# A change to a kernel

A Trainium2 kernel in Tile for eight cores. Each change is traced through the code before it is run; then its result is given, and at the end why.

## The inputs

From the reference program:

~~~python
kernel_name = 'mk_prb_d2_jaxref_r8_932597'
~~~

The reference program's inputs, by name, type and shape, before any split over the cores:

~~~text
L0_attn_x: bfloat16 [2, 1024, 512]
L0_attn_Wq: bfloat16 [512, 512]
L0_attn_bq: bfloat16 [512]
L0_attn_Wk: bfloat16 [512, 16]
L0_attn_bk: bfloat16 [16]
L0_attn_Wv: bfloat16 [512, 16]
L0_attn_bv: bfloat16 [16]
L0_attn_Wo: bfloat16 [512, 512]
L0_attn_bo: bfloat16 [512]
L0_ffn_w_gate_up: bfloat16 [2752, 512]
L0_ffn_w_down: bfloat16 [512, 1376]
L1_attn_Wq: bfloat16 [512, 512]
L1_attn_Wk: bfloat16 [512, 128]
L1_attn_Wv: bfloat16 [512, 128]
L1_attn_Wo: bfloat16 [512, 512]
L1_ffn_W_base: bfloat16 [512, 512]
L1_ffn_b_base: bfloat16 [512]
L1_ffn_W_router: bfloat16 [8, 512]
L1_ffn_lora_A: bfloat16 [8, 16, 512]
L1_ffn_lora_B: bfloat16 [8, 512, 16]
~~~

## The kernel

This version passes the check below.

~~~python
import numpy as np
from concourse import bass, mybir
BF = mybir.dt.bfloat16
F32 = mybir.dt.float32
U32 = mybir.dt.uint32
ACT = mybir.ActivationFunctionType
OP = mybir.AluOpType
EPS = 1e-5
WGU = 4 * 344
WMI = 4 * 81
WDN = 12 * 64
WLB = 64
WTOT = WGU + WMI + WDN + WLB
OM = WGU
OD = WGU + WMI
OL = WGU + WMI + WDN
KV0 = 256 + 34
KV1 = 128 + 136
def input_shard_spec():
    s = ("core_a", "core_b", "hbm")
    return {
        "L0_ffn_w_gate_up": (s, None),
        "L0_ffn_w_down": (s, None),
        "L1_ffn_W_base": (s, None),
        "L1_ffn_W_router": (s, None),
        "L1_ffn_lora_A": (s, None, None),
        "L1_ffn_lora_B": (None, s, None),
    }
def _rope_tables():
    inv = 1.0 / 10000.0 ** (np.arange(0, 16, 2, dtype=np.float32) / np.float32(16))
    ang = np.arange(1024, dtype=np.float32)[:, None] * inv[None, :].astype(np.float32)
    cos, sin = np.cos(ang).astype(np.float32), np.sin(ang).astype(np.float32)
    r = np.arange(128)
    pair = (r % 16) // 2
    c = cos[:, pair].T
    s = sin[:, pair].T * np.where(r % 2 == 0, -1.0, 1.0)[:, None]
    both = np.stack([c, s]).astype(np.float32)
    return np.ascontiguousarray(both.reshape(2, 128, 8, 128).transpose(2, 1, 0, 3))
def _perm():
    p = np.zeros((128, 128), np.float32)
    r = np.arange(128)
    p[r, r ^ 1] = 1.0
    return p
def _core_table():
    t = np.zeros((8, 128, 8), np.float32)
    r = np.arange(128)
    for pid in range(8):
        j = pid % 4
        for k in range(1, 4):
            t[pid, :, k - 1] = 1.0 if (j + k) % 4 > j else 0.0
            t[pid, :, k + 2] = 1.0 - t[pid, 0, k - 1]
        t[pid, :, 6] = (r // 16) % 2 == 0
        t[pid, :, 7] = (r // 16) % 2 == 1
    return t
def kernel(tc, ins, outs):
    nc = tc.nc
    out = outs[0]
    groups = [list(range(8))]
    x = ins["L0_attn_x"][:].rearrange("b n d -> (b n) d")
    from contextlib import ExitStack
    with ExitStack() as es:
        pool = es.enter_context(tc.sbuf_pool(name="main", bufs=1))
        work = es.enter_context(tc.sbuf_pool(name="work", bufs=2))
        ppool = es.enter_context(tc.sbuf_pool(name="probs", bufs=5))
        psS3 = es.enter_context(tc.psum_pool(name="psS3", bufs=1))
        psS2 = es.enter_context(tc.psum_pool(name="psS2", bufs=1))
        psA = es.enter_context(tc.psum_pool(name="psA", bufs=1))
        psM = es.enter_context(tc.psum_pool(name="psM", bufs=2))
        def T(name, shape, dt=BF):
            return pool.tile(list(shape), dt, name=name)
        rope_d = nc.inline_tensor(_rope_tables(), name="rope_tab")
        core_d = nc.inline_tensor(_core_table(), name="core_tab")
        perm_d = nc.inline_tensor(_perm(), name="perm_tab")
        every_kv0 = T("every_kv0", [128, 8, KV0])
        every_w = T("every_w", [128, 8, WTOT])
        every_kv1 = T("every_kv1", [128, 2, 8, KV1])
        every_yB = T("every_yB", [128, 8, 512])
        every_yA = T("every_yA", [128, 2, 8, 256])
        cc = es.enter_context(
            tc.collective(
                replica_groups=groups,
                shared_outs=[every_kv0[:], every_w[:], every_kv1[:], every_yB[:], every_yA[:]],
                sems=7,
            )
        )
        sems = cc.sems
        def bcast(k, dst, src):
            cc.remote_dma_broadcast_einops(dst, src, remote_sem=sems[k], repeat="R p f -> S p R f")
            cc.wait_inc(sems[k], 16, acquire=[dst])
        ps = nc.sync.partition_id()
        offB = nc.sync.snap((ps + (ps & 4)) * 128)
        offA = nc.sync.snap(((ps & 4) * 2 + (7 - (ps & 3))) * 128)
        cB = nc.sync.snap(ps & 3)
        cA = nc.sync.snap(7 - (ps & 3))
        offs = [offB, offA]
        xs = [T("xB", [128, 512]), T("xA", [128, 512])]
        for c in range(2):
            nc.sync.dma_start(out=xs[c][:], in_=x[bass.ds(offs[c], 128), :])
        def ld(name, shape, src, eng=None, dt=BF):
            t = T(name, shape, dt)
            (eng or nc.sync).dma_start(out=t[:], in_=src)
            return t
        def row(name, src, n, eng=None):
            return ld(name, [128, n], src[:].unsqueeze(0).to_broadcast([128, n]), eng)
        wk = ld("wk", [128, 4, 16], ins["L0_attn_Wk"][:].rearrange("(k p) n -> p k n", p=128), nc.scalar)
        bk = row("bk", ins["L0_attn_bk"], 16, nc.scalar)
        wq = ld("wq", [128, 4, 512], ins["L0_attn_Wq"][:].rearrange("(k p) n -> p k n", p=128), nc.scalar)
        wv = ld("wv", [128, 4, 16], ins["L0_attn_Wv"][:].rearrange("(k p) n -> p k n", p=128), nc.scalar)
        bv = row("bv", ins["L0_attn_bv"], 16, nc.scalar)
        bq = row("bq", ins["L0_attn_bq"], 512, nc.scalar)
        ctab = T("ctab", [128, 8], F32)
        nc.sync.dma_start(out=ctab[:], in_=core_d[bass.ds(ps, 1), :, :].rearrange("o p f -> p (o f)"))
        st_gu = T("st_gu", [128, 3, 512])
        gu = ins["L0_ffn_w_gate_up"]
        nc.sync.dma_start(out=st_gu[:, 0:2, :], in_=gu[0:256, :].rearrange("(t p) n -> p t n", p=128))
        nc.sync.dma_start(out=st_gu[0:88, 2, :], in_=gu[256:344, :])
        st_m = T("st_m", [81, 512])
        nc.sync.dma_start(out=st_m[0:64, :], in_=ins["L1_ffn_W_base"][:])
        nc.sync.dma_start(out=st_m[64:80, :], in_=ins["L1_ffn_lora_A"][:].rearrange("e r d -> (e r) d"))
        nc.sync.dma_start(out=st_m[80:81, :], in_=ins["L1_ffn_W_router"][:])
        st_dn = ld("st_dn", [64, 1376], ins["L0_ffn_w_down"][:])
        st_lb = ld("st_lb", [64, 8, 16], ins["L1_ffn_lora_B"][:].rearrange("e o r -> o e r"))
        bo = row("bo", ins["L0_attn_bo"], 512)
        wo0 = T("wo0", [128, 4, 512])
        wo0v = ins["L0_attn_Wo"][:].rearrange("(kb m a d) n -> a kb m d n", kb=2, m=8, a=2)
        for a in range(2):
            for kb in range(2):
                nc.sync.dma_start(out=wo0[:, 2 * a + kb, :], in_=wo0v[a, kb])
        wk1 = ld("wk1", [128, 4, 128], ins["L1_attn_Wk"][:].rearrange("(k p) n -> p k n", p=128))
        wv1 = ld("wv1", [128, 4, 128], ins["L1_attn_Wv"][:].rearrange("(k p) n -> p k n", p=128))
        rope = [T("ropeB", [128, 2, 128], F32), T("ropeA", [128, 2, 128], F32)]
        for c, r in ((0, cB), (1, cA)):
            nc.sync.dma_start(out=rope[c][:], in_=rope_d[bass.ds(r, 1), :, :, :].rearrange("o p t n -> p (o t) n"))
        permf = ld("permf", [128, 128], perm_d[:], dt=F32)
        wq1r = ld("wq1r", [128, 4, 512], ins["L1_attn_Wq"][:].rearrange("(k p) n -> p k n", p=128))
        wo1 = T("wo1", [128, 4, 512])
        wo1v = ins["L1_attn_Wo"][:].rearrange("(i ph q) n -> i q ph n", i=4, ph=4)
        for i in range(4):
            nc.sync.dma_start(out=wo1[32 * i : 32 * i + 32, :, :], in_=wo1v[i])
        bb = row("bb", ins["L1_ffn_b_base"], 512)
        ident = T("ident", [128, 128])
        nc.gpsimd.memset(ident[:], 0.0)
        nc.gpsimd.affine_select(
            out=ident[:], in_=ident[:], pattern=[[-1, 128]], compare_op=OP.not_equal, fill=1.0, base=0, channel_multiplier=1
        )
        tri = T("tri", [128, 128])
        nc.gpsimd.memset(tri[:], 1.0)
        nc.gpsimd.affine_select(
            out=tri[:], in_=tri[:], pattern=[[1, 128]], compare_op=OP.is_ge, fill=0.0, base=0, channel_multiplier=-1
        )
        inv = T("inv", [128, 128])
        nc.vector.memset(inv[:], 1.0 / 128.0)
        mhalf = T("mhalf", [128, 1], F32)
        nc.vector.memset(mhalf[:], -0.5)
        iota8 = T("iota8", [128, 8], F32)
        for e in range(8):
            nc.gpsimd.memset(iota8[:, e : e + 1], float(e))
        kvs0 = T("kvs0", [128, KV0])
        nc.vector.memset(kvs0[:, 256:290], 1.0)
        wkr = T("wkr", [128, 4, 128])
        bkr = T("bkr", [128, 128])
        kv1s = [T("kv1sB", [128, KV1]), T("kv1sA", [128, KV1])]
        for c in range(2):
            nc.gpsimd.memset(kv1s[c][:, 128:264], 1.0)
        wsend = T("wsend", [128, WTOT])
        nc.gpsimd.memset(wsend[:, OD : OD + WDN], 0.0)
        def misc(shape, dt=F32):
            return psM.tile(shape, dt, name="misc")
        def layernorm(src, dst):
            st = work.tile([128, 6], F32, name="bnst")
            nc.vector.bn_stats(st[:], src)
            mv = work.tile([128, 2], F32, name="bnmv")
            nc.vector.bn_aggr(mv[:], st[:])
            ve = work.tile([128, 1], F32, name="bnve")
            nc.vector.tensor_scalar(out=ve[:], in0=mv[:, 1:2], scalar1=EPS, scalar2=None, op0=OP.add)
            rs = work.tile([128, 1], F32, name="bnrs")
            nc.gpsimd.tensor_tensor(out=rs[:], in0=ve[:], in1=mhalf[:], op=OP.pow)
            nc.vector.tensor_scalar(out=dst, in0=src, scalar1=mv[:, 0:1], scalar2=rs[:, 0:1], op0=OP.subtract, op1=OP.mult)
        xnT = T("xnT", [128, 4, 2, 128])
        def ln_T(src, dstT, c):
            xn = work.tile([128, 512], BF, name="xn")
            layernorm(src, xn[:])
            tp = misc([128, 4, 128], BF)
            for k in range(4):
                nc.tensor.transpose(tp[:, k, :], xn[:, 128 * k : 128 * k + 128], ident[:])
            nc.vector.tensor_copy(dstT[:, :, c, :], tp[:])
        Q0 = [T("Q0B", [128, 2, 4, 128]), T("Q0A", [128, 2, 4, 128])]
        kvp = psS2.tile([128, 2, 512], F32, name="s2")
        def k0(c):
            for k in range(4):
                nc.tensor.matmul(kvp[:, c, 0:128], lhsT=wkr[:, k], rhs=xnT[:, k, c], start=(k == 0), stop=False)
            nc.tensor.matmul(kvp[:, c, 0:128], lhsT=bkr[:], rhs=inv[:], start=False, stop=True)
            nc.vector.tensor_copy(kvs0[:, 128 * c : 128 * c + 128], kvp[:, c, 0:128])
        def v0(c):
            for k in range(4):
                nc.tensor.matmul(kvp[:, c, 128:144], lhsT=xnT[:, k, c], rhs=wv[:, k], start=(k == 0), stop=False)
            nc.tensor.matmul(kvp[:, c, 128:144], lhsT=inv[:], rhs=bv[:], start=False, stop=True)
            nc.vector.tensor_copy(kvs0[:, 256 + 17 * c : 272 + 17 * c], kvp[:, c, 128:144])
        def q0_mm(c, qp, ct):
            for k in range(4):
                nc.tensor.matmul(qp[:, ct, :], lhsT=wq[:, k, 128 * ct : 128 * ct + 128], rhs=xnT[:, k, c], start=(k == 0), stop=False)
            nc.tensor.matmul(qp[:, ct, :], lhsT=bq[:, 128 * ct : 128 * ct + 128], rhs=inv[:], start=False, stop=True)
        def q0_ev(c, qp):
            for a in range(2):
                nc.vector.tensor_scalar(
                    out=Q0[c][:, a], in0=qp[:], scalar1=ctab[:, 6 + a : 7 + a], scalar2=None, op0=OP.mult
                )
        nc.vector.tensor_copy(wkr[:].rearrange("p k (r d) -> p k r d", d=16), wk[:].unsqueeze(2).to_broadcast([128, 4, 8, 16]))
        nc.vector.tensor_copy(bkr[:].rearrange("p (r d) -> p r d", d=16), bk[:].unsqueeze(1).to_broadcast([128, 8, 16]))
        ln_T(xs[0][:], xnT, 0)
        k0(0)
        qpB = misc([128, 4, 128])
        for ct in range(4):
            q0_mm(0, qpB, ct)
        ln_T(xs[1][:], xnT, 1)
        q0_ev(0, qpB)
        k0(1)
        for c in range(2):
            v0(c)
        bcast(0, every_kv0[:], kvs0[:])
        def wt_gu(kk):
            box = {}
            def part(kl):
                if kl == 0:
                    box["tp"] = misc([128, 2, 344], BF)
                tp = box["tp"]
                k = 2 * kk + kl
                for t, sz in ((0, 128), (1, 128), (2, 88)):
                    nc.tensor.transpose(
                        tp[:, kl, 128 * t : 128 * t + sz], st_gu[0:sz, t, 128 * k : 128 * k + 128], ident[0:sz, 0:sz]
                    )
                if kl == 1:
                    nc.vector.tensor_copy(wsend[:, 688 * kk : 688 * kk + 688], tp[:].rearrange("p a b -> p (a b)"))
            return [lambda: part(0), lambda: part(1)]
        def wt_m():
            tp = misc([128, 4, 82], BF)
            for k in range(4):
                nc.tensor.transpose(tp[:, k, 0:81], st_m[:, 128 * k : 128 * k + 128], ident[0:81, 0:81])
            nc.vector.tensor_copy(wsend[:, OM : OM + WMI].rearrange("p (k c) -> p k c", k=4), tp[:, :, 0:81])
        def wt_dn():
            box = {}
            def part(h):
                if h == 0:
                    box["tp"] = misc([128, 4, 3, 64], BF)
                tp = box["tp"]
                for r in (2 * h, 2 * h + 1):
                    for t, sz in ((0, 128), (1, 128), (2, 88)):
                        i0 = 344 * r + 128 * t
                        nc.tensor.transpose(tp[0:sz, r, t, :], st_dn[:, i0 : i0 + sz], ident[0:64, 0:64])
                if h == 1:
                    dst = wsend[:, OD : OD + WDN].rearrange("p (r t c) -> p r t c", r=4, t=3)
                    nc.vector.tensor_scalar(out=dst[:, :, 0:2, :], in0=tp[:, :, 0:2, :], scalar1=0.5, scalar2=None, op0=OP.mult)
                    nc.vector.tensor_scalar(out=dst[0:88, :, 2, :], in0=tp[0:88, :, 2, :], scalar1=0.5, scalar2=None, op0=OP.mult)
            return [lambda: part(0), lambda: part(1)]
        def wt_lb():
            tp = misc([128, 64], BF)
            nc.tensor.transpose(tp[:], st_lb[:].rearrange("p e r -> p (e r)"), ident[0:64, 0:64])
            nc.vector.tensor_copy(wsend[:, OL : OL + WLB], tp[:])
        def wt_send():
            bcast(1, every_w[:], wsend[:])
        def gu_w(R, t, sz, k):
            return every_w[:, R, 344 * k + 128 * t : 344 * k + 128 * t + sz]
        def mi_w(k, c0, c1):
            return every_w[:, :, OM + 81 * k + c0 : OM + 81 * k + c1]
        hT = T("hT", [128, 12, 2, 128])
        def ffn_tile(idx):
            R, t = idx // 3, idx % 3
            sz = 88 if t == 2 else 128
            box = {}
            def mm(u):
                fp = box["fp"]
                for k in range(4):
                    nc.tensor.matmul(
                        fp[0:sz, u, :], lhsT=gu_w(R + 4 * u, t, sz, k), rhs=xnT[:, k].rearrange("p c n -> p (c n)"),
                        start=(k == 0), stop=(k == 3),
                    )
            def p0():
                box["fp"] = misc([128, 2, 256])
                mm(0)
                box["th"] = work.tile([128, 256], F32, name="th")
                nc.scalar.activation(box["th"][0:sz], box["fp"][0:sz, 0, :], ACT.Tanh, scale=0.5)
            def p1():
                mm(1)
                fp, th = box["fp"], box["th"]
                t1 = work.tile([128, 256], F32, name="t1")
                nc.vector.scalar_tensor_tensor(out=t1[0:sz], in0=th[0:sz], scalar=1.0, in1=fp[0:sz, 0, :], op0=OP.add, op1=OP.mult)
                nc.vector.tensor_tensor(
                    out=hT[0:sz, idx].rearrange("p c n -> p (c n)"), in0=t1[0:sz], in1=fp[0:sz, 1, :], op=OP.mult
                )
            return [p0, p1]
        okt = T("okt", [128, 12, 16], F32)
        nc.gpsimd.memset(okt[:], 1.0)
        nphase = [0]
        class Stream:
            def __init__(self):
                self.q = []
                self.cols = 0
                self.slot = 0
                self.lag = []
                self.fill = []
                self.ncap = 0
            def cap(self):
                return 1536 if self.ncap % 2 == 0 else 1024
            def add(self, u):
                self.q.append(u)
                self.cols += u["cols"]
                if self.cols >= self.cap():
                    self.emit()
            def emit(self):
                if not self.q:
                    return
                us, n, cap = self.q, self.cols, self.cap()
                self.q, self.cols = [], 0
                if cap == 1536:
                    s = psS3.tile([128, 1536], F32, name="s3")
                else:
                    s = psS2.tile([128, 1024], F32, name="s2")
                self.ncap += 1
                o = 0
                for u in us:
                    i = u["i"]
                    nc.tensor.matmul(
                        s[:, o : o + u["cols"]], lhsT=u["k"]()[32 * i : 32 * i + 32, :], rhs=u["q"]()[32 * i : 32 * i + 32],
                        start=True, stop=True, tile_position=(32 * i, 0),
                    )
                    u["o"] = o
                    o += u["cols"]
                p = ppool.tile([128, 1536], BF, name="p")
                nc.scalar.activation(p[:, 0:n], s[:, 0:n], ACT.Exp, scale=0.25)
                o = 0
                while o < len(us):
                    if us[o].get("mask"):
                        e = o
                        while e < len(us) and us[e].get("mask"):
                            e += 1
                        a0, a1 = us[o]["o"], us[e - 1]["o"] + us[e - 1]["cols"]
                        v = p[:, a0:a1].rearrange("p (c n) -> p c n", n=128)
                        nc.vector.tensor_tensor(
                            out=v, in0=v, in1=tri[:].unsqueeze(1).to_broadcast([128, (a1 - a0) // 128, 128]), op=OP.mult
                        )
                        o = e
                    else:
                        o += 1
                self.lag.append((us, p))
                if len(self.lag) > 1:
                    self.flush()
                self.run_fill()
                self.slot += 1
            def run_fill(self):
                while self.fill and self.fill[0][0] <= self.slot:
                    self.fill.pop(0)[1]()
            def flush(self):
                us, p = self.lag.pop(0)
                for u in us:
                    for acc, sec, v in u["av"]:
                        t = acc.get()
                        acc["left"] -= 1
                        for n in range(u["cols"] // 128):
                            nc.tensor.matmul(
                                t[:, sec + u["h"] + n, :], lhsT=p[:, u["o"] + 128 * n : u["o"] + 128 * n + 128], rhs=v(u["i"], u["a"]),
                                start=(acc["first"] and n == 0), stop=(acc["left"] == 0 and n == u["cols"] // 128 - 1),
                                skip_group_check=True,
                            )
                        acc["first"] = False
                    for acc, sec, v in u["av"]:
                        for (lft, fn) in list(acc["ends"]):
                            if acc["left"] <= lft:
                                acc["ends"].remove((lft, fn))
                                fn(acc.get())
            def drain(self):
                self.emit()
                while self.lag:
                    self.flush()
                while self.fill:
                    self.fill.pop(0)[1]()
        class Acc(dict):
            def __init__(self, left):
                super().__init__(left=left, first=True, ends=[], t=None)
            def get(self):
                if self["t"] is None:
                    self["t"] = psA.tile([128, 16, 17], F32, name="acc")
                return self["t"]
        st = Stream()
        def normalize(acc, dst, ni, ncol):
            nh = ni * ncol
            r = work.tile([128, 16], F32, name="rden")
            nc.vector.reciprocal(r[:, 0:nh], acc[:, :, 16])
            nc.vector.tensor_tensor(
                out=dst, in0=acc[:, :, 0:16].rearrange("p (i c) d -> p i c d", c=ncol),
                in1=r[:, 0:nh].rearrange("p (i c) -> p i c", c=ncol).unsqueeze(3).to_broadcast([128, ni, ncol, 16]), op=OP.mult,
            )
            nc.vector.tensor_tensor(out=okt[:, nphase[0], 0:nh], in0=acc[:, :, 16], in1=r[:, 0:nh], op=OP.max)
            nphase[0] += 1
        kvl0 = T("kvl0", [128, 3, KV0])
        pv = nc.vector.partition_id()
        partner = [None] + [nc.vector.snap((pv & 4) + ((pv + t) & 3)) for t in range(1, 4)]
        def recv_kv0(t):
            nc.vector.tensor_copy(kvl0[:, t - 1, :], every_kv0[:, bass.ds(partner[t], 1), :].rearrange("p o f -> p (o f)"))
        o0 = [T("o0B", [128, 512]), T("o0A", [128, 512])]
        def phase0(c, a, on_end):
            acc = Acc(32)
            def end(t):
                normalize(t, o0[c][:, 256 * a : 256 * a + 256].rearrange("p (c i d) -> p i c d", c=4, i=4), 4, 4)
                on_end(c, a)
            acc["ends"].append((0, end))
            for t in range(4):
                src = kvs0[:] if t == 0 else kvl0[:, t - 1]
                for cc_ in range(2):
                    for i in range(4):
                        st.add({
                            "i": i, "a": a, "cols": 512, "h": 4 * i,
                            "k": lambda src=src, cc_=cc_: src[:, 128 * cc_ : 128 * cc_ + 128],
                            "q": lambda: Q0[c][:, a].rearrange("p c n -> p (c n)"),
                            "av": [(acc, 0, lambda i, a, src=src, cc_=cc_: src[:, 256 + 17 * cc_ : 273 + 17 * cc_])],
                        })
        xn1T = T("xn1T", [128, 4, 2, 128])
        x1 = [T("x1B", [128, 512], F32), T("x1A", [128, 512], F32)]
        Q1 = T("Q1", [128, 2, 2, 4, 128])
        wq1 = T("wq1", [128, 4, 4, 128])
        perm = T("perm", [128, 128])
        zt = [None, None]
        def prep_w1():
            nc.gpsimd.tensor_copy(perm[:], permf[:])
            vq = wq1r[:].rearrange("p k (g c d) -> p k c g d", g=8, c=4)
            for k in range(4):
                for ct in range(4):
                    nc.gpsimd.tensor_copy(wq1[:, k, ct].rearrange("p (g d) -> p g d", g=8), vq[:, k, ct])
        def z_begin(c):
            zt[c] = misc([128, 512])
            nc.tensor.matmul(zt[c][:], lhsT=ident[:], rhs=xs[c][:], start=True, stop=False)
            nc.tensor.matmul(zt[c][:], lhsT=inv[:], rhs=bo[:], start=False, stop=False)
        def z_down(c, r):
            for k in range(3 * r, 3 * r + 3):
                sz = 88 if k % 3 == 2 else 128
                nc.tensor.matmul(
                    zt[c][:], lhsT=hT[0:sz, k, c], rhs=every_w[0:sz, :, OD + 64 * k : OD + 64 * k + 64], start=False, stop=False
                )
        def z_wo(c, a):
            tp = misc([128, 2, 128], BF)
            for k in range(2):
                nc.tensor.transpose(tp[:, k, :], o0[c][:, 256 * a + 128 * k : 256 * a + 128 * k + 128], ident[:])
            oT = work.tile([128, 2, 128], BF, name="oT")
            nc.vector.tensor_copy(oT[:], tp[:])
            for k in range(2):
                nc.tensor.matmul(zt[c][:], lhsT=oT[:, k], rhs=wo0[:, 2 * a + k], start=False, stop=(a == 1 and k == 1))
        def post0_x(c, act):
            ln_T(zt[c][:], xn1T, c)
            if act:
                nc.scalar.activation(x1[c][:], zt[c][:], ACT.Copy)
            else:
                nc.vector.tensor_copy(x1[c][:], zt[c][:])
        def evict(dst, src, act):
            if act:
                nc.scalar.activation(dst, src, ACT.Copy)
            else:
                nc.vector.tensor_copy(dst, src)
        def rope_apply(dst, pa, c, n, act):
            cos = rope[c][:, 0:1, :].to_broadcast([128, n, 128])
            sin = rope[c][:, 1:2, :].to_broadcast([128, n, 128])
            raw = work.tile([128, n, 128], BF, name="rraw")
            evict(raw[:], pa, act)
            t1 = work.tile([128, n, 128], BF, name="rt1")
            nc.vector.tensor_tensor(out=t1[:], in0=pa, in1=cos, op=OP.mult)
            sw = misc([128, n, 128])
            nc.tensor.matmul(sw[:], lhsT=perm[:], rhs=raw[:], start=True, stop=True)
            t2 = work.tile([128, n, 128], BF, name="rt2")
            nc.vector.tensor_tensor(out=t2[:], in0=sw[:], in1=sin, op=OP.mult)
            nc.vector.tensor_tensor(out=dst, in0=t1[:], in1=t2[:], op=OP.add)
        def post0_kv(c, act=False):
            kp = misc([128, 2, 128])
            for k in range(4):
                nc.tensor.matmul(kp[:, 0, :], lhsT=wk1[:, k], rhs=xn1T[:, k, c], start=(k == 0), stop=(k == 3))
            for k in range(4):
                nc.tensor.matmul(kp[:, 1, :], lhsT=xn1T[:, k, c], rhs=wv1[:, k], start=(k == 0), stop=(k == 3))
            nc.vector.tensor_copy(
                kv1s[c][:, 128:264].rearrange("p (g d) -> p g d", d=17)[:, :, 0:16], kp[:, 1].rearrange("p (g d) -> p g d", d=16)
            )
            rope_apply(kv1s[c][:, 0:128].unsqueeze(1), kp[:, 0:1, :], c, 1, act)
            bcast(2 + c, every_kv1[:, c], kv1s[c][:])
        def post0_q(c, h, act=False):
            qp = misc([128, 2, 128])
            for cl in range(2):
                for k in range(4):
                    nc.tensor.matmul(qp[:, cl, :], lhsT=wq1[:, k, 2 * h + cl], rhs=xn1T[:, k, c], start=(k == 0), stop=(k == 3))
            q = work.tile([128, 2, 128], BF, name="q1")
            rope_apply(q[:], qp[:], c, 2, act)
            for a in range(2):
                nc.vector.tensor_scalar(
                    out=Q1[:, c, a, 2 * h : 2 * h + 2], in0=q[:], scalar1=ctab[:, 6 + a : 7 + a], scalar2=None, op0=OP.mult
                )
        z1 = [T("z1B", [128, 512], F32), T("z1A", [128, 512], F32)]
        loraA = T("loraA", [128, 4, 8, 16])
        def prep_lora():
            for k in range(4):
                nc.gpsimd.tensor_copy(loraA[:, k], mi_w(k, 64, 80))
        def ffn1(c):
            lp = misc([128, 8])
            for k in range(4):
                nc.tensor.matmul(lp[:], lhsT=xn1T[:, k, c], rhs=mi_w(k, 80, 81).rearrange("p r o -> p (r o)"), start=(k == 0), stop=(k == 3))
            lg = work.tile([128, 8], F32, name="lg")
            nc.vector.tensor_copy(lg[:], lp[:])
            m8 = work.tile([128, 8], F32, name="m8")
            i8 = work.tile([128, 8], U32, name="i8")
            nc.vector.max_with_indices(m8[:], i8[:], lg[:])
            fi = work.tile([128, 2], F32, name="fi")
            nc.vector.tensor_copy(fi[:], i8[:, 0:2])
            dl = work.tile([128, 1], F32, name="dl")
            nc.vector.tensor_tensor(out=dl[:], in0=m8[:, 1:2], in1=m8[:, 0:1], op=OP.subtract)
            ee = work.tile([128, 1], F32, name="ee")
            nc.scalar.activation(ee[:], dl[:], ACT.Exp)
            den = work.tile([128, 1], F32, name="den")
            nc.vector.tensor_scalar(out=den[:], in0=ee[:], scalar1=1.0, scalar2=0.5, op0=OP.add, op1=OP.mult)
            w0 = work.tile([128, 1], F32, name="w0")
            nc.vector.reciprocal(w0[:], den[:])
            w1 = work.tile([128, 1], F32, name="w1")
            nc.vector.tensor_tensor(out=w1[:], in0=w0[:], in1=ee[:], op=OP.mult)
            s0 = work.tile([128, 8], F32, name="s0")
            nc.vector.tensor_scalar(out=s0[:], in0=iota8[:], scalar1=fi[:, 0:1], scalar2=w0[:, 0:1], op0=OP.is_equal, op1=OP.mult)
            s1 = work.tile([128, 8], F32, name="s1")
            nc.vector.tensor_scalar(out=s1[:], in0=iota8[:], scalar1=fi[:, 1:2], scalar2=w1[:, 0:1], op0=OP.is_equal, op1=OP.mult)
            we = work.tile([128, 8], BF, name="we")
            nc.vector.tensor_tensor(out=we[:], in0=s0[:], in1=s1[:], op=OP.add)
            wr = work.tile([128, 8, 16], BF, name="wr")
            nc.vector.tensor_copy(wr[:], we[:].unsqueeze(2).to_broadcast([128, 8, 16]))
            hp = misc([128, 2, 128])
            nc.tensor.matmul(hp[:, 0, :], lhsT=wr[:].rearrange("p e r -> p (e r)"), rhs=ident[:], start=True, stop=True)
            wT = work.tile([128, 128], F32, name="wT")
            nc.vector.tensor_copy(wT[:], hp[:, 0, :])
            for k in range(4):
                nc.tensor.matmul(hp[:, 1, :], lhsT=loraA[:, k].rearrange("p e r -> p (e r)"), rhs=xn1T[:, k, c], start=(k == 0), stop=(k == 3))
            hs = work.tile([128, 128], BF, name="hs")
            nc.vector.tensor_tensor(out=hs[:], in0=hp[:, 1, :], in1=wT[:], op=OP.mult)
            z = misc([128, 512])
            for k in range(4):
                nc.tensor.matmul(z[:], lhsT=xn1T[:, k, c], rhs=mi_w(k, 0, 64), start=(k == 0), stop=False)
            nc.tensor.matmul(z[:], lhsT=inv[:], rhs=bb[:], start=False, stop=False)
            nc.tensor.matmul(z[:], lhsT=hs[:], rhs=every_w[:, :, OL : OL + 64], start=False, stop=True)
            nc.vector.tensor_tensor(out=z1[c][:], in0=z[:], in1=x1[c][:], op=OP.add)
        isel = [None] + [nc.vector.snap(partner[t] + (8 - (((pv & 3) + t) & 4) * 2)) for t in range(1, 4)]
        qsel = [None] + [nc.vector.snap(1 - ((((pv & 3) + t) & 4) >> 2)) for t in range(1, 4)]
        KVP = T("KVP", [128, 3, KV1])
        KS = T("KS", [128, 3, 128])
        VS = T("VS", [128, 3, 2, 136])
        QS = T("QS", [128, 3, 2, 4, 128])
        ev1 = every_kv1[:].rearrange("p c r f -> p (c r) f")
        def recv_cross(t):
            src = every_kv1[:, 0][:, bass.ds(partner[t], 1), :].rearrange("p o f -> p (o f)")
            nc.vector.tensor_copy(KVP[:, t - 1], src)
        def recv_sel(t):
            src = ev1[:, bass.ds(isel[t], 1), :].rearrange("p o f -> p (o f)")
            nc.vector.tensor_copy(KS[:, t - 1], src[:, 0:128])
            for a in range(2):
                m = ctab[:, t - 1 : t] if a else ctab[:, t + 2 : t + 3]
                nc.vector.tensor_scalar(out=VS[:, t - 1, a], in0=src[:, 128:264], scalar1=m, scalar2=None, op0=OP.mult)
        def recv_q(t):
            nc.vector.tensor_copy(
                QS[:, t - 1].rearrange("p a c n -> p (a c n)"),
                Q1[:, bass.ds(qsel[t], 1)].rearrange("p o a c n -> p (o a c n)"),
            )
        def vg(t):
            return lambda i, a: t[:, 17 * (2 * i + a) : 17 * (2 * i + a) + 17]
        o1 = [T("o1B", [128, 4, 128]), T("o1A", [128, 4, 128])]
        pB = T("pB", [128, 2, 16, 17], F32)
        def diagB(a):
            acc = Acc(4)
            acc["ends"].append((0, lambda t: nc.vector.tensor_copy(pB[:, a], t[:])))
            for i in range(4):
                st.add({
                    "i": i, "a": a, "cols": 512, "h": 4 * i, "mask": True,
                    "k": lambda: kv1s[0][:, 0:128], "q": lambda: Q1[:, 0, a].rearrange("p c n -> p (c n)"),
                    "av": [(acc, 0, vg(kv1s[0][:, 128:264]))],
                })
        def job(kind, t=0):
            if kind == "diagA":
                return kv1s[1][:, 0:128], Q1[:, 1], [(8, vg(kv1s[1][:, 128:264]))], True
            if kind == "own":
                return kv1s[0][:, 0:128], Q1[:, 1], [(8, vg(kv1s[0][:, 128:264]))], False
            if kind == "cross":
                return KVP[:, t - 1, 0:128], Q1[:, 1], [(8, vg(KVP[:, t - 1, 128:264]))], False
            return KS[:, t - 1], QS[:, t - 1], [(0, vg(VS[:, t - 1, 0])), (8, vg(VS[:, t - 1, 1]))], False
        def phase1(ph, order, on_end):
            a, ch = ph // 2, ph % 2
            jobs = [job(*o) for o in order]
            total = sum(4 * len(j[2]) for j in jobs)
            acc = Acc(total)
            seq = [sec for pr in range(0, len(jobs), 2) for _ in range(4) for j in jobs[pr : pr + 2] for sec, _ in j[2]]
            lastB = max(n for n, v in enumerate(seq) if v == 0) + 1
            lastA = max(n for n, v in enumerate(seq) if v == 8) + 1
            def endB(t):
                u = work.tile([128, 8, 17], F32, name="accB")
                nc.vector.tensor_tensor(
                    out=u[:].rearrange("p (i c) d -> p i c d", c=2), in0=t[:, 0:8].rearrange("p (i c) d -> p i c d", c=2),
                    in1=pB[:, a].rearrange("p (i c) d -> p i c d", c=4)[:, :, 2 * ch : 2 * ch + 2, :], op=OP.add,
                )
                normalize(u[:], o1[0][:, ph].rearrange("p (i c d) -> p i c d", i=4, c=2), 4, 2)
                on_end(0, ph)
            def endA(t):
                normalize(t[:, 8:16], o1[1][:, ph].rearrange("p (i c d) -> p i c d", i=4, c=2), 4, 2)
                on_end(1, ph)
            acc["ends"] += [(total - lastB, endB), (total - lastA, endA)]
            for pr in range(0, len(jobs), 2):
                for i in range(4):
                    for ks, q, avs, diag in jobs[pr : pr + 2]:
                        st.add({
                            "i": i, "a": a, "cols": 256, "h": 2 * i, "mask": diag,
                            "k": lambda ks=ks: ks, "q": lambda q=q: q[:, a, 2 * ch : 2 * ch + 2].rearrange("p c n -> p (c n)"),
                            "av": [(acc, sec, v) for sec, v in avs],
                        })
        o1T = [T("o1TB", [128, 4, 128]), T("o1TA", [128, 4, 128])]
        ov = out[:].rearrange("b (k p) n -> b k p n", p=128)
        def o1_T(c, ph):
            tp = misc([128, 128], BF)
            nc.tensor.transpose(tp[:], o1[c][:, ph], ident[:])
            nc.vector.tensor_copy(o1T[c][:, ph], tp[:])
        def wo1_mm(z, c, ph, n0, n1):
            nc.tensor.matmul(z[:, n0:n1], lhsT=o1T[c][:, ph], rhs=wo1[:, ph, n0:n1], start=(ph == 0), stop=(ph == 3), skip_group_check=True)
        zl = [None, None]
        def z1_pre(c):
            zl[c] = misc([128, 512])
            for h in range(1 if c == 0 else 2):
                n0, n1 = (0, 512) if c == 0 else (256 * h, 256 * h + 256)
                for ph in range(3):
                    nc.tensor.matmul(
                        zl[c][:, n0:n1], lhsT=o1T[c][:, ph], rhs=wo1[:, ph, n0:n1],
                        start=(ph == 0 and h == 0), stop=False, skip_group_check=True,
                    )
        def post1(c):
            z = zl[c]
            if c == 0:
                nc.tensor.matmul(z[:], lhsT=o1T[c][:, 3], rhs=wo1[:, 3], start=False, stop=True, skip_group_check=True)
                y = work.tile([128, 512], BF, name="yB")
                nc.vector.tensor_tensor(out=y[:], in0=z[:], in1=z1[c][:], op=OP.add)
                bcast(4, every_yB[:], y[:])
                for b in range(2):
                    nc.sync.dma_start(out=ov[b, 0:4].rearrange("k p n -> p k n"), in_=every_yB[:, 4 * b : 4 * b + 4])
                return
            for h in range(2):
                n0, n1 = 256 * h, 256 * h + 256
                nc.tensor.matmul(z[:, n0:n1], lhsT=o1T[c][:, 3], rhs=wo1[:, 3, n0:n1], start=False, stop=(h == 1), skip_group_check=True)
                y = work.tile([128, 256], BF, name="yA")
                nc.vector.tensor_tensor(out=y[:], in0=z[:, n0:n1], in1=z1[c][:, n0:n1], op=OP.add)
                bcast(5 + h, every_yA[:, h], y[:])
                for r in range(8):
                    eng = nc.sync if r % 2 == 0 else nc.scalar
                    eng.dma_start(out=ov[r // 4, 7 - r % 4][:, n0:n1], in_=every_yA[:, h, r])
        def at(n, f):
            st.fill.append((n, f))
        for t in range(1, 4):
            at(1, lambda t=t: recv_kv0(t))
        n = 1
        for f in wt_gu(0) + wt_gu(1) + [wt_m] + wt_dn() + [wt_lb]:
            at(n, f)
            n += 1
        at(n, wt_send)
        qbox = {}
        def q0A(h):
            if h == 0:
                qbox["q"] = misc([128, 4, 128])
            q0_mm(1, qbox["q"], 2 * h)
            q0_mm(1, qbox["q"], 2 * h + 1)
            if h == 1:
                q0_ev(1, qbox["q"])
        at(10, lambda: q0A(0))
        at(11, lambda: q0A(1))
        at(11, prep_w1)
        n = 13
        for idx in range(12):
            for f in ffn_tile(idx):
                at(n, f)
                n += 1
        at(n, lambda: z_begin(0))
        for r in range(4):
            at(n + r, lambda r=r: z_down(0, r))
        n += 4
        at(n, lambda: z_wo(0, 0))
        at(n + 1, lambda: z_wo(0, 1))
        at(n + 1, lambda: post0_x(0, False))
        at(n + 2, lambda: post0_kv(0))
        at(n + 3, lambda: post0_q(0, 0))
        at(n + 4, lambda: post0_q(0, 1))
        at(n + 4, prep_lora)
        n += 5
        at(n, lambda: z_begin(1))
        for r in range(4):
            at(n + r, lambda r=r: z_down(1, r))
        at(n + 4, lambda: z_wo(1, 0))
        def on_end0(c, a):
            if (c, a) == (1, 1):
                z_wo(1, 1)
                post0_x(1, True)
                post0_q(1, 0, True)
                post0_q(1, 1, True)
                post0_kv(1, True)
                for t in range(1, 4):
                    recv_cross(t)
                for t in range(1, 4):
                    recv_q(t)
                for t in range(1, 4):
                    recv_sel(t)
        for c in range(2):
            for a in range(2):
                phase0(c, a, on_end0)
        diagB(0)
        diagB(1)
        st.emit()
        while st.lag:
            st.flush()
        def on_end1(c, ph):
            o1_T(c, ph)
            if ph == 3:
                post1(c)
        base = st.slot
        at(base + 3, lambda: ffn1(0))
        at(base + 7, lambda: ffn1(1))
        at(base + 20, lambda: z1_pre(0))
        at(base + 24, lambda: z1_pre(1))
        A1 = [("own",)] + [("cross", t) for t in (1, 2, 3)]
        V1 = [("var", t) for t in (1, 2, 3)]
        for ph in range(3):
            phase1(ph, A1 + [("diagA",)] + V1, on_end1)
        phase1(3, V1 + A1 + [("diagA",)], on_end1)
        st.drain()
~~~

## The check

Each version is built for the chip and then run in the instruction-level simulator with its race detector on. The run must end, and the outputs must be finite and agree with the reference within bounds. A version can fail by a data race, a semaphore race, a deadlock, NaN or inf, wrong values, a read of memory that it has not written, or a refusal by the build. The simulator fills memory that was never written with NaN and refuses most reads of bytes that still belong to an earlier tile. Tile gives a tile its slot at its first write; tiles of one tag take their slots in the order in which the code first writes them, while other ready work may be reordered; a deadlock over slots is found when the kernel is built.

## Change 1, to the kernel above

~~~diff
--- before.py
+++ after.py
@@ -150,6 +150,11 @@
         )
         inv = T("inv", [128, 128])
         nc.vector.memset(inv[:], 1.0 / 128.0)
+        warm = T("warm", [128, 512])
+        nc.vector.memset(warm[:], 0.5)
+        wps = psS3.tile([128, 1536], F32, name="s3")
+        for n in range(16):
+            nc.tensor.matmul(wps[:, 512 * (n % 3) : 512 * (n % 3) + 512], lhsT=inv[:], rhs=warm[:], start=True, stop=True)
         mhalf = T("mhalf", [128, 1], F32)
         nc.vector.memset(mhalf[:], -0.5)
         iota8 = T("iota8", [128, 8], F32)
@@ -299,6 +304,7 @@
                 self.lag = []
                 self.fill = []
                 self.ncap = 0
+                self.warm = {}
             def cap(self):
                 return 1536 if self.ncap % 2 == 0 else 1024
             def add(self, u):
@@ -316,6 +322,8 @@
                 else:
                     s = psS2.tile([128, 1024], F32, name="s2")
                 self.ncap += 1
+                for _ in range(self.warm.get(self.slot, 0)):
+                    nc.tensor.matmul(s[:, 0:512], lhsT=inv[:], rhs=warm[:], start=True, stop=True)
                 o = 0
                 for u in us:
                     i = u["i"]
@@ -342,7 +350,7 @@
                     else:
                         o += 1
                 self.lag.append((us, p))
-                if len(self.lag) > 1:
+                if len(self.lag) > 2:
                     self.flush()
                 self.run_fill()
                 self.slot += 1
@@ -419,7 +427,9 @@
         wq1 = T("wq1", [128, 4, 4, 128])
         perm = T("perm", [128, 128])
         zt = [None, None]
+        xbo = T("xbo", [128, 512], F32)
         def prep_w1():
+            nc.gpsimd.tensor_tensor(out=xbo[:], in0=xs[0][:], in1=bo[:], op=OP.add)
             nc.gpsimd.tensor_copy(perm[:], permf[:])
             vq = wq1r[:].rearrange("p k (g c d) -> p k c g d", g=8, c=4)
             for k in range(4):
@@ -427,13 +437,14 @@
                     nc.gpsimd.tensor_copy(wq1[:, k, ct].rearrange("p (g d) -> p g d", g=8), vq[:, k, ct])
         def z_begin(c):
             zt[c] = misc([128, 512])
-            nc.tensor.matmul(zt[c][:], lhsT=ident[:], rhs=xs[c][:], start=True, stop=False)
-            nc.tensor.matmul(zt[c][:], lhsT=inv[:], rhs=bo[:], start=False, stop=False)
+            if c == 1:
+                nc.tensor.matmul(zt[c][:], lhsT=ident[:], rhs=xs[c][:], start=True, stop=False)
+                nc.tensor.matmul(zt[c][:], lhsT=inv[:], rhs=bo[:], start=False, stop=False)
         def z_down(c, r):
             for k in range(3 * r, 3 * r + 3):
                 sz = 88 if k % 3 == 2 else 128
                 nc.tensor.matmul(
-                    zt[c][:], lhsT=hT[0:sz, k, c], rhs=every_w[0:sz, :, OD + 64 * k : OD + 64 * k + 64], start=False, stop=False
+                    zt[c][:], lhsT=hT[0:sz, k, c], rhs=every_w[0:sz, :, OD + 64 * k : OD + 64 * k + 64], start=(c == 0 and k == 0), stop=False
                 )
         def z_wo(c, a):
             tp = misc([128, 2, 128], BF)
@@ -444,11 +455,12 @@
             for k in range(2):
                 nc.tensor.matmul(zt[c][:], lhsT=oT[:, k], rhs=wo0[:, 2 * a + k], start=False, stop=(a == 1 and k == 1))
         def post0_x(c, act):
-            ln_T(zt[c][:], xn1T, c)
             if act:
+                ln_T(zt[c][:], xn1T, c)
                 nc.scalar.activation(x1[c][:], zt[c][:], ACT.Copy)
             else:
-                nc.vector.tensor_copy(x1[c][:], zt[c][:])
+                nc.vector.tensor_tensor(out=x1[c][:], in0=zt[c][:], in1=xbo[:], op=OP.add)
+                ln_T(x1[c][:], xn1T, c)
         def evict(dst, src, act):
             if act:
                 nc.scalar.activation(dst, src, ACT.Copy)
@@ -697,6 +709,10 @@
                     recv_q(t)
                 for t in range(1, 4):
                     recv_sel(t)
+        for n in range(13):
+            st.warm[n] = 1
+        for n in range(54, 90):
+            st.warm[n] = 1
         for c in range(2):
             for a in range(2):
                 phase0(c, a, on_end0)
@@ -707,13 +723,15 @@
             st.flush()
         def on_end1(c, ph):
             o1_T(c, ph)
+            if (c, ph) == (0, 2):
+                z1_pre(0)
             if ph == 3:
                 post1(c)
+                if c == 0:
+                    z1_pre(1)
         base = st.slot
         at(base + 3, lambda: ffn1(0))
         at(base + 7, lambda: ffn1(1))
-        at(base + 20, lambda: z1_pre(0))
-        at(base + 24, lambda: z1_pre(1))
         A1 = [("own",)] + [("cross", t) for t in (1, 2, 3)]
         V1 = [("var", t) for t in (1, 2, 3)]
         for ph in range(3):
~~~

### Trace

1. Diff, in order.
- New `warm` (SBUF [128,512] bf16) and `wps` (tag "s3" of psS3, 3 banks), with 16 matmuls into it.
- `self.warm` dict. `emit` may issue one [128,512] matmul into `s[:, 0:512]` before the score matmuls.
- Flush threshold: `len(self.lag) > 1` becomes `> 2`, touching `p` tiles and `acc` timing.
- New `xbo` (SBUF F32), written on GpSimd in `prep_w1`.
- `z_begin(0)` only names its misc tile; `z_down` gets `start=(c == 0 and k == 0)`.
- `post0_x(0)` adds `xbo` into `x1` and normalizes from `x1`.
- `st.warm` is set for slots 0–12 and 54–89.
- `z1_pre(0)` and `z1_pre(1)` move from fills into `on_end1`.

2. Preamble warm-up. `inv` and `warm` are memset on VectorE before the matmuls read them. Both are bf16, with K=128 and M=128. Targets are columns 0, 512 and 1024 by `n % 3`, the last (n=15) at 0, so each output is exactly one 2 KiB bank. `wps` has no reader; the next "s3" tile comes from `emit` at slot 0, written by the same engine. Nothing holds `wps` past its sixteenth matmul, so that slot comes free.

3. Names. `emit` reads `warm` as a closure of `kernel`, not the attribute; the method skips class scope, so `rhs=warm[:]` is the tile. The count is `self.warm.get(self.slot, 0)`. Reusing `n` does no harm: later `n = 1` and `n = 13` reset it before the `at` calls, and the new loops come after those calls.

4. Does the in-emit warm matmul spoil the scores? It writes `s[:, 0:512]` with start and stop, setting bits on bank 0. The first unit in phase 0 covers 512 columns with `start=True`, which clears the bits and overwrites. In phase 1 units are 256 wide: unit 0 (0:256) and unit 1 (256:512) each start, so both overwrite. Every column read by `s[:, 0:n]` is rewritten, since a batch has at least 512 columns (slot 54 has exactly one unit of 512). No warm value survives.

5. Could the warm matmul and the row-tiled unit collide in bank 0? The Trainium skill's PSUM page warns of TensorE writes from different row tiles to one bank. Warm uses all 128 rows, so it includes row group i of the unit; they are not disjoint row tiles running side by side. The TensorE page states that matmuls start and complete in program order. In phase 1 the two units in a bank come from `for i ... for ks... in jobs[pr : pr + 2]`, hence share i, and capacities of 4 and 6 units keep pairs whole. No concurrent pair of row tiles appears.

6. Lag of 2. Up to three `p` tiles wait before a flush; the pool has `bufs=5`. `psA` has one slot, but flush stays in order and the end callbacks run inside it, so the previous `acc` is read before the next `get()` is written.

7. Do later callbacks miss their fills? Phase 0 has 4×32 units of 512, five per two slots. Index 63 (end of (0,1)) is emitted in slot 25 and flushed at 27; `z_wo(0,1)` runs at 42. Index 95 (end of (1,0)) is emitted in 38 and flushed at 40; `z_wo(1,0)` runs at 50. Index 127 is emitted in slot 50 and flushed at 52. By then `z_begin(1)` (46), `z_down(1,r)` (46–49) and `z_wo(1,0)` have run. diagB begins at slot 51 and needs Q1[:,0] (fills 44, 45) and kv1s[0] (43). The `while st.lag` loop empties everything before phase 1, so KVP, KS, QS and Q1[:,1] exist.

8. `zt[0]`. The first write is now `z_down(0,0)`, k=0, sz=128, 512 columns, start set: the whole bank. k=1..11 and `z_wo` accumulate; stop is at a=1, k=1. The identity and bias matmuls are gone, so x + bo must return elsewhere. `xbo` is `xs[0] + bo`; the removed `inv` product summed 128 rows of bo/128, which is bo. The value is equal and slightly less rounded.

9. `xbo` legality and order. The GpSimd add reads two bf16 SBUF tiles and writes F32 SBUF; no PSUM. It is written at fill 11 and read at fill 42, a data dependency on the tile. VectorE's add takes one PSUM input (`zt`) and one SBUF input. `ln_T(x1[c][:])` comes after `x1` is written, and bn_stats over 512 F32 columns matches the earlier use. For c=1 the old order and path remain.

10. `z1_pre(0)` placement. For ph<3 the order ends with var jobs, whose last unit carries sections 0 and 8: endB fires, then endA. At (0,2) `o1_T(0,2)` runs first, so o1T[0][0..2] exist before `z1_pre(0)` reads them. `z1_pre(1)` runs after `post1(0)` at (0,3); (1,2) finished in the preceding phase, so o1T[1][0..2] exist. In phase 3 section 0 ends in the second job pair, while section 8 ends at diagA, so `z1_pre(1)` precedes `post1(1)`.

11. Could two misc slots deadlock? `zl[0]` holds one from (0,2) to `post1(0)`. In between come only `o1_T(1,2)` and `o1_T(0,3)`, which use the other slot in turn. `ffn1` at base+3 and base+7 precedes them: phase 1 takes about 6.4 slots per phase, so (0,2) falls near base+21. `zl[1]` is written after `post1(0)` reads `zl[0]`; then only `o1_T(1,3)` needs a slot. At most two are live, one fewer long holder than before. z1[0] and z1[1] exist before `post1`.

12. Space. `warm` is 1024 B and `xbo` 2048 B. Main comes to about 167 KB, work about 19 KB, probs 15 KB; with 3 KB more this is near 205,000 B against about 212,992 B, leaving roughly 8 KB. PSUM stays 3+2+1+2 banks.

13. Weighing. No fault followed from a step. The riskiest new access is the warm matmul into bank 0 ahead of a row-tiled score matmul; it is covered by in-order matmuls and the unit's `start=True`. The forecast is that the version should pass.

Verdict before the run: it passes the check (chance of passing: 86 in 100).

### Result

The version passed the check.

## Why change 1 passed

A near version read memory that it had not written, or went out of bounds:

~~~text
concourse.bass_interp.WorkerFailure: Worker process crashed during simulation: 1 (exit code 1), 2 (exit code 1), 3 (exit code 1), 4 (exit code 1), 5 (exit code 1), 6 (exit code 1), 7 (exit code 1), 8 (exit code 1)
Worker 1 raised RuntimeError: Attempt to read data for sbuf tensor o1TB_342 (id: 81) accessed memory that's uninitialized
(The other workers' errors are in this exception's `raised`, and on stderr.)
~~~

From that version to this one:

~~~diff
--- before.py
+++ after.py
@@ -724,11 +724,13 @@
         def on_end1(c, ph):
             o1_T(c, ph)
+            if (c, ph) == (0, 2):
+                z1_pre(0)
             if ph == 3:
                 post1(c)
+                if c == 0:
+                    z1_pre(1)
         base = st.slot
         at(base + 3, lambda: ffn1(0))
         at(base + 7, lambda: ffn1(1))
-        at(base + 20, lambda: z1_pre(0))
-        at(base + 24, lambda: z1_pre(1))
         A1 = [("own",)] + [("cross", t) for t in (1, 2, 3)]
         V1 = [("var", t) for t in (1, 2, 3)]
~~~

The easiest place to break was `z1_pre(0)`, which reads `o1T[0][:, ph]` for ph 0 to 2. Nothing in it waits for slice 2 to be written; only the order in which the Python calls emit code puts `o1_T(0, 2)` first.

The near version already flushes at `len(self.lag) > 2` but calls it by `at(base + 20, lambda: z1_pre(0))`. Diag and phase 0 use 136 units, so base is 55 and phase 1 starts on a four-unit slot. Batches then alternate four and six units. The 96th unit, which ends ph 2, is emitted at base+19. With a lag of one it was flushed at base+20, just before that slot's `run_fill`; that protected the passing kernel. With a lag of two it is flushed at base+21, so the fill at base+20 reads slice 2 unwritten. The message names `o1TB`, which is `o1T[0]`.

Here `if (c, ph) == (0, 2): z1_pre(0)` follows `o1_T(c, ph)` in the same callback, so write precedes read whatever the lag. `z1_pre(1)` follows `post1(0)`, after (1, 2) has ended in the previous phase. The rule comes from the code and the message: Tile orders a read after a write only if the write was issued earlier.

On a chip. No chip run of this version is shown, and a pass in the simulator leaves that open.

The trace in hindsight. The forecast was right. Step 10 decided it: `o1_T(0,2)` runs before `z1_pre(0)`. Step 11 places (0,2) "near base+21", which recounts to exactly base+21, yet never sets this beside the removed base+20 fill.

One false statement is in step 11: "one fewer long holder than before". In the earlier kernel section 0 of phase 3 ends with the 111th unit, emitted at base+22 and flushed at base+23, so `post1(0)` came before `z1_pre(1)` at base+24. There was one long holder at a time then too. The conclusion of at most two live misc tiles stands.

Step 12 rests on an approximate total; the build settles that it fits. The pass also settles, for the checker, the warm matmuls and the `xbo` route.

To carry over. When a pipeline lag is deepened, recount the slot at which each producer is flushed against every fill scheduled at a fixed slot. A read with no slack, here a fill at base+20 against a flush at base+20, breaks unless it is called after its producer.
